# A change to a kernel

A Trainium2 kernel in raw Bass. Each change is traced through the code before it is run; then its result is given, and at the end why.

## The inputs

From the reference program:

~~~python
kernel_name = 'mk_prb_d1_jaxref_r4_d6b382'
~~~

The reference program's inputs, by name, type and shape:

~~~text
L0_attn_x: float32 [4, 1024, 256]
L0_attn_fwd_in_w: float32 [256, 1024]
L0_attn_fwd_conv_w: float32 [512, 4]
L0_attn_fwd_conv_b: float32 [512]
L0_attn_fwd_xproj_w: float32 [512, 48]
L0_attn_fwd_dt_w: float32 [16, 512]
L0_attn_fwd_dt_b: float32 [512]
L0_attn_fwd_A_log: float32 [512, 16]
L0_attn_fwd_Dp: float32 [512]
L0_attn_fwd_out_w: float32 [512, 256]
L0_attn_bwd_in_w: float32 [256, 1024]
L0_attn_bwd_conv_w: float32 [512, 4]
L0_attn_bwd_conv_b: float32 [512]
L0_attn_bwd_xproj_w: float32 [512, 48]
L0_attn_bwd_dt_w: float32 [16, 512]
L0_attn_bwd_dt_b: float32 [512]
L0_attn_bwd_A_log: float32 [512, 16]
L0_attn_bwd_Dp: float32 [512]
L0_attn_bwd_out_w: float32 [512, 256]
L0_ffn_ln_gamma: float32 [256]
L0_ffn_ln_beta: float32 [256]
L0_ffn_router_w: float32 [8, 256]
L0_ffn_w12: float32 [8, 2048, 256]
L0_ffn_w3: float32 [8, 256, 1024]
~~~

## The kernel

This version passes the check below. Parts that the changes do not touch are left out, as marked.

~~~python
from collections import namedtuple
from contextlib import ExitStack
import numpy as np
import concourse.bass as bass
from concourse import mybir
F32 = mybir.dt.float32
I32 = mybir.dt.int32
U32 = mybir.dt.uint32
ALU = mybir.AluOpType
ACT = mybir.ActivationFunctionType
AX_X = mybir.AxisListType.X
P = 128
BATCH, L, D = 4, 1024, 256
# ... lines 14 to 16 left out
NS = 16
RANK = 16
TAPS = 4
HALO = TAPS - 1
H = 512
TT = H // P
TILES = BATCH * L // P
UNITS = 4
DIR = (0, 0, 1, 1)
HALF = (0, 1, 1, 0)
EX, CAP, FF = 8, 1280, 1024
FB = FF // P
CH = 160
CR = CH // 2
ITERS = BATCH * UNITS * TT
SLOTS = EX * CAP
NPI = NS // TT
CLAMP = 10000.0
# ... lines 35 to 42 stand in the diff
HT0 = 4
STEPS = NPI * ET
Iteration = namedtuple("Iteration", "b uu q g epi pro")
PE_AT = dict(xi=-6, conv=(-3, -2), proj=3, v=5, c=5, y=17, z=10, turn=14, out=(16, 16), slots=1, gate=(7, 9, 12, 14),
             up=(8, 11, 13, 15), down=(17, 19, 20, 21), rows=23)
# ... lines 48 to 54 stand in the diff
        def sb(name, shape, dt=F32):
            return ctx.enter_context(nc.sbuf_tensor(name, shape, dt))
        def sem(name):
            return ctx.enter_context(nc.semaphore(name))
# ... lines 59 to 69 stand in the diff
        ps_x = bank("ps_x")
        ps_hT = [bank("ps_hT0"), bank("ps_hT1")]
        ps_m = [bank("ps_m0"), bank("ps_m1")]
# ... lines 73 to 83 left out
        taps = sb("taps", [P, ET * HALO, P])
        negA = [sb(f"negA{d}", [P, NS, ET]) for d in range(2)]
        out_w = [sb(f"out_w{d}", [P, ET, D]) for d in range(2)]
# ... lines 87 to 100 stand in the diff
        h = [hy[:, i * ET * H:(i + 1) * ET * H].rearrange("p (e t) -> p e t", e=ET) for i in range(2)]
        y = [hy[:, (2 + i) * ET * H:(3 + i) * ET * H].rearrange("p (t e) -> p t e", t=TT)
# ... lines 103 to 117 left out
        xnE = sb("xnE", [P, KD, P])
        sz = sb("sz", [P, E])
        yg = sz
# ... lines 121 to 126 stand in the diff
        gs = [sb(f"gs{i}", [P, 2 * CH]) for i in range(2)]
        hm = sb("hm", [P, FB, CH])
        ybT = sb("ybT", [P, KD, CH])
        ybr = sb("ybr", [CR, 2 * D])
        taken = {}
        def view(owner, n):
            at = taken.get(owner.name, 0)
            taken[owner.name] = at + n
            flat = owner[:, :, :].rearrange("p a b -> p (a b)") if len(owner.shape) == 3 else owner[:, :]
            assert at + n <= flat.shape[1]
            return flat[:, at:at + n]
        def tiles_of(ap, n):
            return ap.rearrange("p (t s) -> p t s", t=n)
        xg = [tiles_of(view(hy, GT * D), GT) for _ in range(2)]
        xfg = [tiles_of(view(hy, GT * D), GT) for _ in range(2)]
        spare = wmoe[1]
# ... lines 143 to 150 left out
        ones, below = view(spare, P), view(spare, P)
        rt = tiles_of(view(spare, KD * EX), KD)
# ... lines 153 to 170 stand in the diff
                                                        sem("s_slot"),
                                                        [sem(f"s_scat{i}") for i in range(SCATTERS)])
        s_places = sem("s_places")
        SCATTERED = 16 * 2 * (TILES // SCATTERS)
        a_ready, scan_done, b_ready = sem("a_ready"), sem("scan_done"), sem("b_ready")
        ht_ready, stt_done, saved, bbc_in = sem("ht_ready"), sem("stt_done"), sem("saved"), sem("bbc_in")
        xnp_in, xi_mm, xi_sb, halo = sem("xnp_in"), sem("xi_mm"), sem("xi_sb"), sem("halo")
        tap_now, tap = sem("tap_now"), sem("tap")
        taps_made, taps_out, taps_in = sem("taps_made"), sem("taps_out"), sem("taps_in")
        halo0, th_done, u2_done, proj_mm = sem("halo0"), sem("th_done"), sem("u2_done"), sem("proj_mm")
        c_mm, c_done = sem("c_mm"), sem("c_done")
        proj_sb, bT_out, v_mm, sp_step = sem("proj_sb"), sem("bT_out"), sem("v_mm"), sem("sp_step")
        d_done, du_done, yi_mm, yi_done = sem("d_done"), sem("du_done"), sem("yi_mm"), sem("yi_done")
        xne_in, z_mm, tz_done, sz_done = sem("xne_in"), sem("z_mm"), sem("tz_done"), sem("sz_done")
        yg_done, ygT_mm, ygT_sb, o_mm, o_sb, o_out = (sem("yg_done"), sem("ygT_mm"), sem("ygT_sb"), sem("o_mm"),
                                                      sem("o_sb"), sem("o_out"))
# ... lines 187 to 198 stand in the diff
            def held(s, value):
                eng.wait_ge(s, value)
                eng.sem_inc(gates[name], 1)
# ... lines 202 to 221 left out
        def at(b, uu, q):
# ... lines 223 to 228 left out
            first, last = (isinstance(b, int) and b == n for n in (0, BATCH - 1))
            return Iteration(b, uu, q, g, not (first and uu == 0), not (last and uu == UNITS - 1))
        def due(step, s, before, now, after):
            return (before, now, after)[1 - step // STEPS] if step % STEPS == s else None
        def first_g(b, uu):
            return b * (UNITS * TT) + uu * TT
        def order(d, q):
            return q if d == 0 else (TT - 1) - q
        def token_tile(b, uu, tt):
            return (b + uu // UNITS) * (L // P) + (HALF[uu % UNITS] * TT) + tt
        def pro_tt(uu, q):
            return order(DIR[uu % UNITS], q)
        def epi_tt(uu, q):
            return order(DIR[(uu + 2) % UNITS], q)
        block = ctx.enter_context(nc.Block())
        @block.sync
# ... lines 245 to 251 stand in the diff
            def load_x(group, i):
                eng.dma_start(xg[i], x[bass.ds(group * GT, GT)].rearrange("t p d -> p t d")).then_inc(s_x[i], 16)
# ... lines 254 to 270 left out
            eng.wait_ge(taps_made, 1)
            eng.dma_start(taps_d[1], taps[:].rearrange("p k t -> p (k t)")).then_inc(taps_out, 16)
# ... lines 273 to 282 stand in the diff
                              w12T[bass.ds(e, 1), :, bass.ds(part * f, f)].rearrange("a (k p) f -> p (a k) f", p=P))\
                   .then_inc(w_in[i], 16)
# ... lines 285 to 287 left out
            def first_pair(k2, last):
                for i in range(2):
                    for t in range(GT):
                        k = k2 * (2 * GT) + (i * GT + t)
                        held(s_lnTs, k + 1)
                        eng.dma_start(xnT_d[bass.ds(k, 1)].rearrange("a p k t -> p (a k t)"),
# ... lines 294 to 301 stand in the diff
                eng.wait_ge(s_xst[i], 16 * GT)
            eng.dma_start(xnP[:], xnT_d[token_tile(0, 0, 0)]).then_inc(xnp_in, 16)
# ... lines 304 to 320 left out
            def load_bbc(uu, q, slices):
                held(bT_out, slices * 16)
# ... lines 323 to 344 stand in the diff
                    end = isinstance(q, int) and q == TT - 1
                    if not end:
                        if before:
# ... lines 348 to 360 stand in the diff
                            held(ybT_mm, expert0)
# ... lines 362 to 375 stand in the diff
                    load_bbc(uu + 1, 0, g + 1 + TT)
                if now and not after:
                    held(b_ready, ITERS * 2 * NPI)
                    for i in range(TT):
# ... lines 380 to 416 stand in the diff
                eng.memset(xi[:, :, 0:HALO] if d == 0 else xi[:, :, P:P + HALO], 0.0).then_inc(halo0, 1)
            def move_halo(d, ps):
                held(tap, ps + 1)
                tail, head = xi[:, :, P:P + HALO], xi[:, :, 0:HALO]
                src, dst = (tail, head) if d == 0 else (head, tail)
# ... lines 422 to 430 stand in the diff
                part = bass.ds(tt * P, P)
                eng.tensor_tensor(duT[uu % 2][:, half, part], dT[uu % 2][:, half, part], u2[:, half, :], ALU.mult)\
                   .then_inc(du_done, 1)
            def gate_y(uu, q, es, unit_end):
# ... lines 435 to 437 left out
                eng.tensor_tensor(yg[:], y[uu % 2][:, bass.ds(tt, 1), :].rearrange("p a e -> p (a e)"), sz[:],
                                  ALU.mult).then_inc(yg_done, 1)
            def times_gate(g, i):
# ... lines 441 to 444 left out
                eng.tensor_tensor(hm[:, 2 * i:2 * i + 2, :].rearrange("p f c -> p (f c)"), tu[i % 2][:], gs[i % 2][:],
                                  ALU.mult).then_inc(hm_done, 1)
            zero_halo(0)
            def make_taps(d):
                diagonal = ident.rearrange("p (a t) -> p a t", a=1).broadcast_to([P, ET * HALO, P])
                for e in range(ET):
                    weight = cv_w[d][:, e, 0:HALO].rearrange("p (k a) -> p k a", a=1).broadcast_to([P, HALO, P])
# ... lines 452 to 486 stand in the diff
                        n, half = j // 2, j % 2
# ... lines 488 to 491 left out
                        eng.tensor_tensor(bm[j % 2][:], duT[uu % 2][:, 2 * half:2 * half + 2, :],
                                          bbc[:, bass.ds(q % 2, 1), n, :].broadcast_to([P, 2, H]),
                                          ALU.mult).then_inc(b_ready, 1)
                    if j == 0 and before:
                        save(before, NPI - 1)
# ... lines 497 to 502 stand in the diff
                            times_gate(it.g, i)
                    it = due(2 * POOL_AT["halo"], *near)
# ... lines 505 to 510 left out
                    for i, step in enumerate(POOL_AT["du"]):
                        it = due(2 * step, *near)
                        if it and it.pro:
                            make_du((it.uu + 1) % UNITS, it.q, it.g + TT, i)
                    it = due(2 * POOL_AT["gated"], *near)
# ... lines 516 to 537 stand in the diff
            def transposed(k, i, t, first):
# ... lines 539 to 542 left out
                eng.activation(lnT[t % 2], ps_hT[t % 2][:, :], ACT.Copy).then_inc(s_lnTs, 1)
            def first_pair(k2, first):
                for i in range(2):
                    grp = k2 * 2 + i
                    for r in range(2):
                        held(s_var, grp * 2 + (r + 1))
                        eng.activation(sd, ve, ACT.Sqrt).then_inc(s_sd, 1)
                        if not (first and i == 0):
                            for t in (2 * r, 2 * r + 1):
                                transposed((grp - 1) * GT + t, i, t, first and i == 1 and t < 2)
# ... lines 553 to 569 left out
            def tanh_conv(ps):
                held(tap, ps + 1)
                held(u2_done, ps)
                eng.activation(th[:], cv, ACT.Tanh, scale=0.5).then_inc(th_done, 1)
# ... lines 574 to 598 left out
            def y_init(uu, q, ps, es):
# ... lines 600 to 602 left out
                eng.activation(y[uu % 2][:, bass.ds(pro_tt(uu, q), 1), :].rearrange("p a e -> p (a e)"),
                               ps_q[:, :], ACT.Copy).then_inc(yi_done, 1)
            def tanh_z(es):
                held(z_mm, es + 1)
                held(ygT_mm, es)
                eng.activation(sz[:], ps_q[:, :], ACT.Tanh, scale=0.5).then_inc(tz_done, 1)
            def ygT_out(es):
                held(ygT_mm, es + 1)
                held(o_out, es * 16)
                eng.activation(ygT[:], ps_q[:, :], ACT.Copy, scale=0.5).then_inc(ygT_sb, 1)
            def o_out_sb(es):
                held(o_mm, es + 1)
                eng.activation(o_sbuf, ps_q[:, 0:D], ACT.Copy).then_inc(o_sb, 1)
# ... lines 616 to 620 left out
            def tanh_g(g, i):
# ... lines 622 to 624 left out
                eng.activation(tg[i % 2][:], ps_m[0][:, 0:2 * CH], ACT.Tanh, scale=0.5).then_inc(tg_done, 1)
                eng.activation(gs[i % 2][:], ps_m[0][:, 0:2 * CH], ACT.Copy, scale=0.5).then_inc(gs_done, 1)
            def ybT_out(g):
                held(ybT_mm, g + 1)
                held(ybr_mm, g)
                eng.activation(ybT[:], ps_m[0][:, 0:KD * CH].rearrange("p (k c) -> p k c", k=KD), ACT.Copy)\
# ... lines 631 to 638 stand in the diff
            eng.wait_ge(s_dif, 1)
            eng.activation(ev[:, 0, :], ev[:, 1, :], ACT.Exp).then_inc(s_exp, 1)
            eng.wait_ge(s_w, 16 * 16)
            for d in range(2):
                eng.activation(negA[d][:], negA[d][:], ACT.Exp).then_inc(s_neg, 1)
            eng.wait_ge(s_neg, 2)
            for d in range(2):
                eng.activation(negA[d][:], negA[d][:], ACT.Copy, scale=-1.0).then_inc(s_neg, 1)
            eng.wait_ge(s_neg, 4)
# ... lines 648 to 658 left out
            def iteration(before, now, after):
                if now and isinstance(now.q, int) and now.q == 0:
                    held(d_done, now.g + TT)
                for s in range(STEPS):
                    if now:
                        b, uu, q, g, _, _ = now
# ... lines 665 to 670 left out
                        eng.activation(ex_of(s)[:, :], dT[uu % 2][:, e, :], ACT.Exp,
                                       scale=negA[DIR[uu]][:, bass.ds(q * NPI + n, 1), e]).then_inc(a_ready, 1)
                    near = [s, before, now, after]
# ... lines 674 to 720 left out
            for q in range(TT):
                held(z_mm, ITERS - TT + q + 1)
                eng.activation(end_sz[q], end_bank[q][:, :], ACT.Tanh, scale=0.5).then_inc(tz_done, 1)
            for q in range(TT):
                held(ygT_mm, ITERS - TT + q + 1)
                eng.activation(end_ygT[q], end_bank[q][:, :], ACT.Copy, scale=0.5).then_inc(ygT_sb, 1)
            for q in range(TT):
                held(o_mm, ITERS - TT + q + 1)
# ... lines 729 to 741 stand in the diff
                    eng.wait_ge(s_xf, grp + 1)
                    for t in range(GT):
                        k = grp * GT + t
                        if not (first and i == 0 and t < 2):
                            eng.wait_ge(s_lnTs, k - 1)
                        for j, src in enumerate((xg[i], xfg[i])):
                            for c in range(KD):
                                o = (j * KD + c) * P
                                ins = eng.transpose(ps_hT[t % 2][:, o:o + P], src[:, t, c * P:(c + 1) * P], ident)
                        ins.then_inc(s_lnT, 1)
                        if not (first and i == 0 and t == 0):
                            logits(grp * GT + (t - 1), (t + 1) % 2)
# ... lines 754 to 807 left out
            def y_start(d, ps, es):
                eng.wait_ge(d_done, ps + 1)
                if es is not None:
                    eng.wait_ge(o_sb, es + 1)
# ... lines 812 to 815 left out
            def z_in(d, es, pro):
                eng.wait_ge(xne_in, es * 16 + 16)
                if pro:
                    eng.wait_ge(d_done, es + (2 * TT + 1))
                eng.wait_ge(o_sb, es)
# ... lines 821 to 824 left out
            def yg_turn(es):
                eng.wait_ge(sz_done, es + 1)
                eng.wait_ge(yg_done, es + 1)
# ... lines 828 to 830 left out
            def out_proj(d, es, i):
                if i == 0:
                    eng.wait_ge(ygT_sb, es + 1)
                for e in (2 * i, 2 * i + 1):
                    ins = eng.matmul(ps_q[:, 0:D], ygT[:, e * P:(e + 1) * P], out_w[d][:, e, :],
                                     start=(e == 0), stop=(e == ET - 1))
# ... lines 837 to 843 stand in the diff
                        o = k * CH + j * CR
                        ins = eng.transpose(ps_m[1][:, o:o + CR], xbr[:, j, k * P:(k + 1) * P], ident[0:CR, 0:CR])
                ins.then_inc(xbT_mm, 1)
            def gate_or_up(w, g, i, up):
# ... lines 848 to 852 left out
                else:
                    eng.wait_ge(tu_done, g * 4 + i)
                    if i == 0:
                        eng.wait_ge(ybr_sb, g)
# ... lines 857 to 862 left out
            def down(w, g, i):
# ... lines 864 to 871 left out
                if i == 3:
                    ins.then_inc(ybT_mm, 1)
            def rows_turn(g):
                eng.wait_ge(ybT_sb, g + 1)
                eng.wait_ge(xbT_sb, min(g + 2, ITERS) if isinstance(g, int) else g + 2)
# ... lines 877 to 910 left out
            def iteration(before, now, after):
                if now and now.uu % 2 == 0 and isinstance(now.q, int) and now.q == 0:
                    held(w_in[now.uu // 2], now.b * (32 * FB) + 32 * FB)
                for s in range(STEPS):
# ... lines 915 to 917 left out
                    near = [s, before, now, after]
# ... lines 919 to 956 left out
                    if it and it.pro:
                        first = isinstance(it.g, int) and it.g == 0
# ... lines 959 to 967 left out
            eng.wait_ge(xne_in, 16 * ITERS)
            eng.wait_ge(o_sb, ITERS - TT)
            eng.wait_ge(yi_done, ITERS)
            eng.wait_ge(c_done, ITERS)
            eng.wait_ge(scan_done, ITERS * NPI * ET + SCAN0)
# ... lines 973 to 977 left out
            for q in range(TT):
                eng.wait_ge(sz_done, ITERS - TT + q + 1)
                eng.wait_ge(yg_done, ITERS - TT + q + 1)
# ... lines 981 to 983 left out
            for q in range(TT):
                eng.wait_ge(ygT_sb, ITERS - TT + q + 1)
# ... lines 986 to 988 left out
                ins.then_inc(o_mm, 1)
# ... lines 990 to 996 stand in the diff
                    ins.then_inc(s_step, 1)
                    count[0] += 1
                    eng.wait_ge(s_step, base + count[0])
                return step, count
            LN_STEPS = 15
            def inverse_root(src, r, grp, step):
# ... lines 1003 to 1009 left out
                eng.tensor_scalar(ve, mv[:, :, 1], EPS, None, ALU.add).then_inc(s_var, 1)
                eng.wait_ge(s_sd, grp * 2 + (r + 1))
# ... lines 1012 to 1016 left out
            def first_pair(k2, first):
                for i in range(2):
                    grp = k2 * 2 + i
                    step, count = stepper(grp * LN_STEPS)
                    eng.wait_ge(s_x[i], k2 * 16 + 16)
                    inverse_root(xg[i], 0, grp, step)
                    for t in range(GT):
                        ins = eng.tensor_scalar(xg[i][:, t, :], xg[i][:, t, :], mv[:, t, 0:1], rs[:, t:t + 1],
                                                ALU.subtract, ALU.mult)
                    step(ins)
# ... lines 1027 to 1033 stand in the diff
                                                       op1=ALU.mult)
                    ins.then_inc(s_scaled, 1)
                    eng.wait_ge(s_scaled, grp + 1)
                    for t in range(GT):
                        ins = eng.scalar_tensor_tensor(out=xfg[i][:, t, :], in0=xfg[i][:, t, :],
                                                       scalar=rs[:, t:t + 1], in1=bet, op0=ALU.mult,
                                                       op1=ALU.add)
                    ins.then_inc(s_xf, 1)
            GROUPS = TILES // GT
# ... lines 1043 to 1045 left out
            def make_u2(ps):
                eng.wait_ge(th_done, ps + 1)
                eng.wait_ge(yi_mm, ps)
                eng.wait_ge(du_done, 2 * ps)
                eng.scalar_tensor_tensor(out=u2[:], in0=th[:], scalar=1.0, in1=cv, op0=ALU.add,
# ... lines 1051 to 1059 stand in the diff
                                         in1=sp[:], op0=ALU.max, op1=ALU.add).then_inc(d_done, 1)
            def silu_z(es):
                eng.wait_ge(tz_done, es + 1)
                eng.scalar_tensor_tensor(out=sz[:], in0=sz[:], scalar=1.0, in1=ps_q[:, :], op0=ALU.add,
                                         op1=ALU.mult).then_inc(sz_done, 1)
            def times_up(g, i):
                eng.wait_ge(tg_done, g * 4 + (i + 1))
                eng.wait_ge(u_mm, g * 4 + (i + 1))
                eng.scalar_tensor_tensor(out=tu[i % 2][:], in0=tg[i % 2][:], scalar=1.0, in1=ps_m[1][:, 0:2 * CH],
                                         op0=ALU.add, op1=ALU.mult).then_inc(tu_done, 1)
            def keep_halo(ps):
                eng.wait_ge(tap, ps + 1)
                eng.tensor_copy(xi[:, :, 0:HALO], xi[:, :, P:P + HALO]).then_inc(halo, 1)
            eng.wait_ge(s_w, 16 * 16)
            keep_halo(0)
            step, _ = stepper(GROUPS * LN_STEPS)
# ... lines 1076 to 1091 left out
            eng.tensor_tensor(both, oh[0], oh[1], ALU.add).then_inc(s_places, 1)
# ... lines 1093 to 1102 left out
            for k in range(2):
                step(eng.tensor_tensor(prod, pos, oh[k], ALU.mult))
# ... lines 1105 to 1119 stand in the diff
                    ins = eng.tensor_scalar(diag[d][:, e, :], ident, dp[d][:, e:e + 1], 0.5, ALU.mult, ALU.mult)
            ins.then_inc(s_diag, 1)
            for ps in range(TT):
                if ps:
                    keep_halo(ps)
                    make_u2(ps)
# ... lines 1126 to 1135 stand in the diff
                s = n * ET + e
                flip = slice(None) if DIR[it.uu] == 0 else slice(None, None, -1)
# ... lines 1138 to 1148 left out
            def add_state(it, n, tt):
# ... lines 1150 to 1155 left out
                eng.wait_ge(stt_done, it.g * 16 + (k + 1))
                eng.scalar_tensor_tensor(out=y[par][:, tt, :], in0=ps_hT[tt % 2][:, :],
                                         scalar=c_t[par][:, tt, bass.ds(it.q * NPI + n, 1)],
                                         in1=y[par][:, tt, :], op0=ALU.mult, op1=ALU.add)\
                   .then_inc(stt_done, 1)
            def iteration(before, now, after):
                for s in range(STEPS):
# ... lines 1163 to 1167 left out
                    near = [s, before, now, after]
# ... lines 1169 to 1182 left out
            for q in range(TT):
# ... lines 1184 to 1206 stand in the diff
        return np.ascontiguousarray(a.reshape(ET, P, -1).transpose(1, 0, 2))
    pre = {k: np.asarray(v) for k, v in inputs.items()}
    got = {
        "x": pre["L0_attn_x"].reshape(TILES, P, D),
        "ln_g": pre["L0_ffn_ln_gamma"],
        "ln_b": pre["L0_ffn_ln_beta"],
# ... lines 1213 to 1219 stand in the diff
        w = {k: pre[f"L0_attn_{name}_{k}"] for k in
             ("in_w", "conv_w", "conv_b", "xproj_w", "dt_w", "dt_b", "A_log", "Dp", "out_w")}
# ... lines 1222 to 1235 left out
def kernel(**inputs):
    import concourse.bacc as _bacc
    from concourse.bass_utils import run_bass_kernel_spmd as _run
    nc = _bacc.Bacc("TRN2", target_bir_lowering=False, num_devices=1)
    arrays, aps = {}, {}
# ... lines 1241 to 1249 stand in the diff
~~~

## The check

Each version is built for the chip and then run in the instruction-level simulator with its race detector on. The run must end, and the outputs must be finite and agree with the reference within bounds. A version can fail by a data race, a semaphore race, a deadlock, NaN or inf, wrong values, a read of memory that it has not written, or a refusal by the build. The simulator fills memory that was never written with NaN and refuses most reads of bytes that still belong to an earlier tile. The race detector takes semaphore waits and drains, with what follows from them, as order. Queue order serves between TensorE's matmuls and transposes, except in the row-tile case below; on another engine it does not order a compute instruction's write after an earlier compute instruction's read, whatever the distance. It also counts as data races, when nothing orders them, two engines on one PSUM bank and 32-partition quadrant, reads included; two matmuls from different row tiles of one tiling mode into one bank and quadrant; and two Pool instructions in which different Q7 cores both read or both write the same 16 partitions, the cores being counted from each operand's start partition. A wait on an engine's compute instruction covers its earlier compute instructions. Most reads of SBUF or PSUM bytes last written under another tensor's name are refused, padding included.

## Change 1, to the kernel above

~~~diff
--- before.py
+++ after.py
@@ -35,8 +35,8 @@
 EPS = 1e-5
 BROW = RANK + NS
 GT = 4
-ZR = SLOTS // (2 * P * (TILES // GT))
-RING = 4
+TOKENS = TILES * P
+SR = SLOTS // P
 SCATTERS = 4
 SCAN0 = 2
 STT0 = 4
@@ -48,7 +48,7 @@
 ACT_AT = dict(xi=-5, conv=-3, tanh=2, proj=4, c=6, softplus=6, log=7, y=18, z=11, turn=15, out=17,
               slots=2, gate=(8, 10, 13, 15), down=22, rows=24, third=9)
 DVE_AT = dict(u2=2, delta=9, z=12, up=(9, 12, 14, 16))
-POOL_AT = dict(halo=0, du=(6, 6), gated=7, hidden=(6, 7, 8, 9))
+POOL_AT = dict(gather=-3, accum=9, scatter=13, halo=0, du=(6, 6), gated=7, hidden=(6, 7, 8, 9))
 def mixed_block(nc, x, ln_g, ln_b, routerT, w12T, w3T, mamba, const, out):
     ctx = ExitStack()
     with ctx:
@@ -59,11 +59,10 @@
         def dram(name, shape):
             return nc.dram_tensor(name, shape, F32).ap()
         xnT_d = dram("xnT_d", (TILES, P, KD, P))
-        xb_d = dram("xb_d", (SLOTS, D))
-        yb_d = dram("yb_d", (SLOTS, D))
+        xf_d = dram("xf_d", (TOKENS + CH, D))
+        table_d = nc.dram_tensor("table_d", (SLOTS, 2), I32).ap()
         bT_d = dram("bT_d", (2, NS, H))
         taps_d = dram("taps_d", (2, P, ET * HALO * P))
-        yd_d = dram("yd_d", (2, TILES, P, D))
         def bank(name):
             return ctx.enter_context(nc.psum_tensor(name, [P, 512], F32))
         ps_a = [bank("ps_a0"), bank("ps_a1")]
@@ -87,14 +86,10 @@
         wmoe = [sb(f"wmoe{i}", [P, KD * 2 * FF + FB * D]) for i in range(2)]
         w12 = [w[:, 0:KD * 2 * FF].rearrange("p (k f) -> p k f", k=KD) for w in wmoe]
         w3 = [w[:, KD * 2 * FF:].rearrange("p (j n) -> p j n", j=FB) for w in wmoe]
-        gate_w = sb("gate_w", [P, 2, TILES])
-        slot_sc = sb("slot_sc", [P, 2, TILES], I32)
-        slot_ga = sb("slot_ga", [P, 2, TILES], I32)
         big = sb("big", [P, 2 * NPI * H + 2 * ET * H])
         bbc = big[:, 0:2 * NPI * H].rearrange("p (a n t) -> p a n t", a=2, n=NPI)
         odd = [big[:, o:o + ET * H].rearrange("p (e t) -> p e t", e=ET)
                for o in (2 * NPI * H, 2 * NPI * H + ET * H)]
-        xf_all = big[:, 0:TILES * D].rearrange("p (t d) -> p t d", t=TILES)
         dT = [sb("dT0", [P, ET, H])[:, :, :], odd[0]]
         duT = [sb("duT0", [P, ET, H])[:, :, :], odd[1]]
         hy = sb("hy", [P, 2 * ET * H + 2 * TT * E])
@@ -121,6 +116,8 @@
         ygT = sb("ygT", [P, E])
         o_sbuf = ygT[:, 0:D]
         xbr = sb("xbr", [CR, 2, D])
+        from_row = sb("from_row", [CR, 2, 2], I32)
+        to_row = sb("to_row", [CR, 2, 2], I32)
         xbT = sb("xbT", [P, KD, CH])
         tg = [sb(f"tg{i}", [P, 2 * CH]) for i in range(2)]
         tu = tg
@@ -153,18 +150,21 @@
         ixf, slf, kp = [tiles_of(view(spare, 2 * TILES), 2) for _ in range(3)]
         ev = tiles_of(view(spare, 2 * TILES), 2)
         rsum = view(spare, TILES)
-        fin = [[view(wmoe[0], D) for _ in range(3)] for _ in range(RING)]
-        fga = [[view(wmoe[0], D) for _ in range(2)] for _ in range(RING)]
-        fo = [view(wmoe[0], D) for _ in range(RING)]
+        blank = view(spare, SR * 2).bitcast(I32).rearrange("p (r c) -> p r c", c=2)
+        ids = view(spare, SR + TILES)
+        slot_sc = tiles_of(view(spare, 2 * TILES).bitcast(I32), 2)
+        entry = view(spare, 4 * TILES).bitcast(I32).rearrange("p (k t c) -> p k t c", k=2, c=2)
         end_bank = [ps_q, ps_x, ps_a[0], ps_a[1]]
         end_xn = [big[:, q * D:(q + 1) * D].rearrange("p (k t) -> p k t", k=KD) for q in range(TT)]
         end_sz = [dT[0][:, q, :] for q in range(TT)]
         end_ygT = [duT[0][:, q, :] for q in range(TT)]
         end_o = [big[:, (TT + q) * D:(TT + q + 1) * D] for q in range(TT)]
         s_const, s_w = sem("s_const"), sem("s_w")
-        s_zero, s_zfill, s_neg, s_diag, s_mem = sem("s_zero"), sem("s_zfill"), sem("s_neg"), sem("s_diag"), sem("s_mem")
+        s_zero, s_blank, s_neg, s_diag, s_mem = sem("s_zero"), sem("s_blank"), sem("s_neg"), sem("s_diag"), sem("s_mem")
+        s_rows, s_base = sem("s_rows"), sem("s_base")
         s_x = [sem("s_x0"), sem("s_x1")]
-        s_var, s_sd, s_step, s_xf, s_xfc = sem("s_var"), sem("s_sd"), sem("s_step"), sem("s_xf"), sem("s_xfc")
+        s_var, s_sd, s_step, s_xf = sem("s_var"), sem("s_sd"), sem("s_step"), sem("s_xf")
+        s_xfst = [sem("s_xfst0"), sem("s_xfst1")]
         s_lnT, s_lnTs, s_lg = sem("s_lnT"), sem("s_lnTs"), sem("s_lg")
         s_xst = [sem("s_xst0"), sem("s_xst1")]
         s_scaled, s_cum, s_dif, s_exp, s_slot, s_scat = (sem("s_scaled"), sem("s_cum"), sem("s_dif"), sem("s_exp"),
@@ -187,12 +187,9 @@
         w_in = [sem("w_in0"), sem("w_in1")]
         xb_in, xbT_mm, xbT_sb, g_mm, u_mm = sem("xb_in"), sem("xbT_mm"), sem("xbT_sb"), sem("g_mm"), sem("u_mm")
         tg_done, gs_done, tu_done, hm_done = sem("tg_done"), sem("gs_done"), sem("tu_done"), sem("hm_done")
+        from_in, to_in = sem("from_in"), sem("to_in")
         ybT_mm, ybT_sb, ybr_mm, ybr_sb, yb_out = (sem("ybT_mm"), sem("ybT_sb"), sem("ybr_mm"), sem("ybr_sb"),
                                                   sem("yb_out"))
-        f_in = [sem(f"f_in{i}") for i in range(RING)]
-        f_ga = [sem(f"f_ga{i}") for i in range(RING)]
-        f_dve = sem("f_dve")
-        f_out = [sem(f"f_out{i}") for i in range(RING)]
         gates = {"sp": sem("gate_sp"), "pool": sem("gate_pool"), "act": sem("gate_act"),
                  "dve": sem("gate_dve"), "pe": sem("gate_pe")}
         def holder(eng, name):
@@ -245,7 +242,8 @@
         def _(eng):
             held = holder(eng, "sp")
             eng.dma_start(cst[:, :], const[:, 0:P + EX]).then_inc(s_const, 16)
-            eng.dma_start(below, const[:, P + EX:]).then_inc(s_const, 16)
+            eng.dma_start(below, const[:, P + EX:2 * P + EX]).then_inc(s_const, 16)
+            eng.dma_start(ids, const[:, 2 * P + EX:]).then_inc(s_const, 16)
             eng.dma_start(gam, ln_g.partition_broadcast(P)).then_inc(s_const, 16)
             eng.dma_start(bet, ln_b.partition_broadcast(P)).then_inc(s_const, 16)
             eng.dma_start(rt, routerT.rearrange("(k p) e -> p k e", p=P)).then_inc(s_const, 16)
@@ -273,10 +271,9 @@
             eng.wait_ge(taps_made, 2)
             eng.dma_start(taps_d[0], taps[:].rearrange("p k t -> p (k t)")).then_inc(taps_out, 16)
             eng.wait_ge(s_zero, 1)
-            zrows = xb_d.rearrange("(c p r) d -> c p (r d)", p=P, r=ZR)
-            def fill_zeros(c):
-                eng.dma_start(zrows[bass.ds(c, 1)].rearrange("a p n -> p (a n)"),
-                              duT[0].rearrange("p e t -> p (e t)")[:, 0:ZR * D]).then_inc(s_zfill, 16)
+            for rows in (xf_d, out):
+                eng.dma_start(rows[TOKENS:TOKENS + CH].rearrange("(p j) d -> p (j d)", j=2), duT[0][0:CR, 0, :])\
+                   .then_inc(s_rows, 16)
             def load_expert_part(e, i, part):
                 f = 2 * FF // FB
                 eng.dma_start(w12[i][:, :, bass.ds(part * f, f)],
@@ -294,8 +291,9 @@
                                       lnT[t % 2][:, 0:D]).then_inc(s_xst[t % 2], 16)
                     if not last:
                         load_x(k2 * 2 + (i + 2), i)
-                    fill_zeros(k2 * 4 + 2 * i)
-                    fill_zeros(k2 * 4 + (2 * i + 1))
+                    held(s_xf, k2 * 2 + (i + 1))
+                    eng.dma_start(xf_d[bass.ds((k2 * 2 + i) * (GT * P), GT * P)]
+                                  .rearrange("(t p) d -> p t d", p=P), xfg[i]).then_inc(s_xfst[i], 16)
                     load_expert_part(0, 0, k2 * 2 + i)
             first_pair(0, False)
             for i in range(2):
@@ -323,22 +321,28 @@
                 rows = bT_d[uu % 2][bass.ds(q * NPI, NPI), :].rearrange("(a n) t -> a (n t)", a=1)
                 eng.dma_start(bbc[:, bass.ds(q % 2, 1)].rearrange("p a n t -> p (a n t)"),
                               rows.broadcast_to([P, NPI * H])).then_inc(bbc_in, 16)
-            def load_slots(g, previous):
-                held(xbT_mm, previous)
-                eng.dma_start(xbr[:], xb_d[bass.ds(g * CH, CH)].rearrange("(j p) d -> p j d", p=CR))\
-                   .then_inc(xb_in, 16)
-            def store_epi(b, uu, q, es):
-                held(o_sb, es + 1)
-                eng.dma_start(yd_d[DIR[uu % UNITS]][bass.ds(token_tile(b, uu, epi_tt(uu, q)), 1)]
-                              .rearrange("a p d -> p (a d)"), o_sbuf).then_inc(o_out, 16)
+            def load_from(g):
+                held(xb_in, g * 32)
+                eng.dma_start(from_row[:], table_d[bass.ds(g * CH, CH)].rearrange("(p j) c -> p j c", j=2))\
+                   .then_inc(from_in, 16)
+            def load_to(g):
+                held(yb_out, g * 32)
+                eng.dma_start(to_row[:], table_d[bass.ds(g * CH, CH)].rearrange("(p j) c -> p j c", j=2))\
+                   .then_inc(to_in, 16)
+            eng.wait_ge(s_slot, 1)
+            eng.dma_start(table_d.rearrange("(p r) c -> p (r c)", p=P), blank.rearrange("p r c -> p (r c)"))\
+               .then_inc(s_blank, 16)
             for q in range(TT):
                 load_pro(0, (q + 1) // TT, (q + 1) % TT, q + 1)
                 store_b(0, q, q)
-            eng.wait_ge(s_scat[0], SCATTERED)
             load_bbc(0, 0, TT)
-            for i in range(1, SCATTERS):
+            for i in range(SCATTERS):
                 eng.wait_ge(s_scat[i], SCATTERED)
-            load_slots(0, 0)
+            load_from(0)
+            load_to(0)
+            for t in range(0, TILES, GT):
+                eng.dma_start(out[t * P:(t + GT) * P].rearrange("(t p) d -> t p d", p=P), x[t:t + GT])\
+                   .then_inc(s_base, 16)
             def iteration(before, now, after):
                 if now:
                     b, uu, q, g, _, _ = now
@@ -348,13 +352,11 @@
                             held(b_ready, g * (2 * NPI))
                         held(bbc_in, g * 16 + 16)
                         load_bbc(uu, q + 1, first_g(b, uu) + TT)
-                if before and before.epi:
-                    store_epi(before.b, before.uu - 1, before.q, before.g - TT)
                 if now and after and after.pro:
                     load_pro(after.b, after.uu + 1, after.q, after.g + TT)
                 if now:
                     if after:
-                        load_slots(g + 1, g + 1)
+                        load_from(g + 1)
                     if not (isinstance(b, int) and b == BATCH - 1 and uu >= 2):
                         expert0 = first_g(b, uu - uu % 2)
                         if not (isinstance(expert0, int) and expert0 == 0):
@@ -362,14 +364,12 @@
                         load_expert_part(b * 2 + (uu // 2 + 1), 1 - uu // 2, (uu % 2) * TT + q)
                     if after and after.epi:
                         load_epi(after.b, after.uu - 1, after.q, after.g - TT)
-                if before:
-                    held(ybr_sb, before.g + 1)
-                    eng.dma_start(yb_d[bass.ds(before.g * CH, CH)].rearrange("(j p) d -> p j d", p=CR),
-                                  ybr[:].rearrange("p (j d) -> p j d", j=2)).then_inc(yb_out, 16)
                 if now and now.pro:
                     store_b(uu + 1, q, g + TT)
                 if now and end and now.pro and uu % 2 == 0:
                     load_taps(DIR[(uu + 2) % UNITS], g + TT + 1)
+                if before and now:
+                    load_to(now.g)
                 if now and end and now.pro:
                     held(b_ready, g * (2 * NPI))
                     held(bbc_in, g * 16 + 16)
@@ -380,37 +380,12 @@
                         tile = token_tile(BATCH - 1, UNITS - 1, epi_tt(UNITS - 1, i))
                         eng.dma_start(end_xn[i], xnT_d[tile]).then_inc(xne_in, 16)
             run(eng, iteration)
-            def store_result(t, i):
-                held(f_dve, t * 4 + 4)
-                eng.dma_start(out[bass.ds(t, 1)].rearrange("a p d -> p (a d)"), fo[i]).then_inc(f_out[i], 16)
-            def last_tile(k, i, first):
-                t = k * RING + i
-                if not first:
-                    store_result(t - RING, i)
-                eng.dma_start(fin[i][0], x[bass.ds(t, 1)].rearrange("a p d -> p (a d)")).then_inc(f_in[i], 16)
-                for d in range(2):
-                    eng.dma_start(fin[i][1 + d], yd_d[d][bass.ds(t, 1)].rearrange("a p d -> p (a d)"))\
-                       .then_inc(f_in[i], 16)
-            eng.wait_ge(ybT_mm, first_g(BATCH - 1, 2))
-            eng.wait_ge(o_out, 16 * (ITERS - TT))
-            for i in range(RING):
-                last_tile(0, i, True)
-            early = (BATCH - 1) * (L // P) // RING
-            with eng.Fori(1, early) as k:
-                for i in range(RING):
-                    last_tile(k, i, False)
+            eng.wait_ge(yb_out, 32 * ITERS)
             eng.wait_ge(o_out, 16 * ITERS)
-            for k in range(early, TILES // RING):
-                for i in range(RING):
-                    last_tile(k, i, False)
-            for i in range(RING):
-                store_result(TILES - RING + i, i)
-            for i in range(RING):
-                eng.wait_ge(f_out[i], 16 * (TILES // RING))
         @block.gpsimd
         def _(eng):
             held = holder(eng, "pool")
-            eng.memset(duT[0], 0.0).then_inc(s_zero, 1)
+            eng.memset(duT[0][0:CR, 0, :], 0.0).then_inc(s_zero, 1)
             eng.memset(ones, 1.0).then_inc(s_mem, 1)
             eng.memset(dtT, 1.0).then_inc(s_mem, 1)
             def zero_halo(d):
@@ -422,9 +397,6 @@
                 eng.tensor_copy(dst, src).then_inc(halo, 1)
             def make_du(uu, q, ps, i):
                 half = slice(2 * i, 2 * i + 2)
-                if isinstance(ps, int) and ps == TT and i == 0:
-                    for part in range(SCATTERS):
-                        eng.wait_ge(s_scat[part], SCATTERED)
                 held(d_done, ps + 1)
                 held(u2_done, ps + 1)
                 tt = pro_tt(uu, q)
@@ -452,35 +424,52 @@
                     ins = eng.tensor_tensor(taps[:, e * HALO:(e + 1) * HALO, :], diagonal[:, 0:HALO, :], weight,
                                             ALU.mult)
                 ins.then_inc(taps_made, 1)
-            eng.wait_ge(s_const, 16 * 5)
+            eng.wait_ge(s_const, 16 * 6)
             eng.wait_ge(s_w, 16 * 16)
             make_taps(1)
             eng.wait_ge(taps_out, 16)
             make_taps(0)
-            def first_pair(k2):
-                for i in range(2):
-                    grp = k2 * 2 + i
-                    held(s_xf, grp + 1)
-                    eng.tensor_copy(xf_all[:, bass.ds(grp * GT, GT), :], xfg[i]).then_inc(s_xfc, 1)
-            with eng.Fori(0, TILES // (2 * GT)) as k2:
-                first_pair(k2)
-            eng.wait_ge(s_slot, 1)
-            eng.wait_ge(s_xfc, TILES // GT)
-            eng.wait_ge(s_zfill, 16 * (SLOTS // (P * ZR)))
+            eng.wait_ge(s_exp, 2)
+            eng.wait_ge(s_blank, 16)
             for part in range(SCATTERS):
                 for t in range(part * TILES // SCATTERS, (part + 1) * TILES // SCATTERS):
                     for k in range(2):
-                        eng.indirect_dma_start(xb_d, bass.IndirectOffsetOnAxis(ap=slot_sc[:, k, t:t + 1], axis=0),
-                                               xf_all[:, t, :], None, bounds_check=SLOTS - 1, oob_is_err=False)\
+                        eng.indirect_dma_start(table_d, bass.IndirectOffsetOnAxis(ap=slot_sc[:, k, t:t + 1], axis=0),
+                                               entry[:, k, t, :], None, bounds_check=SLOTS - 1, oob_is_err=False)\
                            .then_inc(s_scat[part], 16)
             def save(it, n):
                 held(scan_done, it.g * 16 + (4 * n + 4 + SCAN0))
                 col = H - 1 if DIR[it.uu] == 0 else 0
                 eng.tensor_copy(state[:, bass.ds(it.q * NPI + n, 1), :],
                                 h[n % 2][:, :, col:col + 1].rearrange("p e a -> p a e")).then_inc(saved, 1)
+            def gather_rows(g):
+                held(from_in, g * 16 + 16)
+                held(xbT_mm, g)
+                for j in range(2):
+                    eng.indirect_dma_start(xbr[:, j, :], None, xf_d,
+                                           bass.IndirectOffsetOnAxis(ap=from_row[:, j, 0:1], axis=0)).then_inc(xb_in, 16)
+            def add_rows(g, added):
+                held(ybr_sb, g + 1)
+                held(o_out, added)
+                for j in range(2):
+                    eng.indirect_dma_start(out, bass.IndirectOffsetOnAxis(ap=to_row[:, j, 0:1], axis=0),
+                                           ybr[:, j * D:(j + 1) * D], None, bounds_check=TOKENS + CH - 1,
+                                           compute_op=ALU.add).then_inc(yb_out, 16)
+            def add_tile(b, uu, q, es, added):
+                held(o_sb, es + 1)
+                held(yb_out, added)
+                eng.dma_start(out[bass.ds(token_tile(b, uu, epi_tt(uu, q)) * P, P)], o_sbuf, accum_op=ALU.add)\
+                   .then_inc(o_out, 16)
+            eng.wait_ge(s_rows, 32)
+            for i in range(2):
+                eng.wait_ge(s_xfst[i], 16 * (TILES // (2 * GT)))
+            for part in range(SCATTERS):
+                eng.wait_ge(s_scat[part], SCATTERED)
             def iteration(before, now, after):
                 if now and isinstance(now.q, int) and now.q == 0:
                     held(du_done, 2 * now.g + 2 * TT)
+                    if isinstance(now.g, int) and now.g == 0:
+                        eng.wait_ge(s_base, 16 * (TILES // GT))
                 for j in range(2 * NPI):
                     if now:
                         b, uu, q, g, _, _ = now
@@ -497,6 +486,15 @@
                     if j in (3, 5, 7) and now:
                         save(now, (j - 3) // 2)
                     near = [2 * j, before, now, after]
+                    it = due(2 * POOL_AT["gather"], *near)
+                    if it:
+                        gather_rows(it.g)
+                    it = due(2 * POOL_AT["accum"], *near)
+                    if it and it.epi:
+                        add_tile(it.b, it.uu - 1, it.q, it.g - TT, it.g * 32)
+                    it = due(2 * POOL_AT["scatter"], *near)
+                    if it:
+                        add_rows(it.g, (it.g - TT + 1) * 16 if it.epi else 0)
                     for i, step in enumerate(POOL_AT["hidden"]):
                         it = due(2 * step, *near)
                         if it:
@@ -516,22 +514,16 @@
                     if it and it.epi:
                         gate_y((it.uu - 1) % UNITS, it.q, it.g - TT, first_g(it.b, it.uu) * NS + STT0)
             run(eng, iteration)
-            eng.wait_ge(yb_out, 16 * ITERS)
-            for t in range(TILES):
-                if t == RING:
-                    eng.wait_ge(stt_done, ITERS * NS + STT0)
-                    for q in range(TT):
-                        held(sz_done, ITERS - TT + q + 1)
-                        eng.tensor_tensor(end_sz[q], y[(UNITS - 1) % 2][:, epi_tt(UNITS - 1, q), :], end_sz[q],
-                                          ALU.mult).then_inc(yg_done, 1)
-                if t >= RING:
-                    eng.wait_ge(f_dve, 4 * (t - RING + 1))
-                for k in range(2):
-                    eng.indirect_dma_start(fga[t % RING][k], None, yb_d,
-                                           bass.IndirectOffsetOnAxis(ap=slot_ga[:, k, t:t + 1], axis=0))\
-                       .then_inc(f_ga[t % RING], 16)
-            for i in range(RING):
-                eng.wait_ge(f_ga[i], 32 * (TILES // RING))
+            eng.wait_ge(stt_done, ITERS * NS + STT0)
+            for q in range(TT):
+                held(sz_done, ITERS - TT + q + 1)
+                eng.tensor_tensor(end_sz[q], y[(UNITS - 1) % 2][:, epi_tt(UNITS - 1, q), :], end_sz[q],
+                                  ALU.mult).then_inc(yg_done, 1)
+            eng.wait_ge(yb_out, 32 * ITERS)
+            for q in range(TT):
+                held(o_sb, ITERS - TT + q + 1)
+                tile = token_tile(BATCH - 1, UNITS - 1, epi_tt(UNITS - 1, q))
+                eng.dma_start(out[tile * P:(tile + 1) * P], end_o[q], accum_op=ALU.add).then_inc(o_out, 16)
         @block.scalar
         def _(eng):
             held = holder(eng, "act")
@@ -631,8 +623,13 @@
                    .then_inc(ybT_sb, 1)
             def ybr_out(g):
                 held(ybr_mm, g + 1)
-                held(yb_out, g * 16)
-                eng.activation(ybr[:], ps_m[1][0:CR, :], ACT.Copy).then_inc(ybr_sb, 1)
+                held(yb_out, g * 32)
+                held(to_in, g * 16 + 16)
+                weight = to_row[:].bitcast(F32)
+                for j in range(2):
+                    ins = eng.activation(ybr[:, j * D:(j + 1) * D], ps_m[1][0:CR, j * D:(j + 1) * D], ACT.Copy,
+                                         scale=weight[:, j, 1:2])
+                ins.then_inc(ybr_sb, 1)
             xi_out(0, 0)
             conv_now(0, 0)
             tanh_conv(0)
@@ -729,13 +726,10 @@
                 if q == 0:
                     eng.wait_ge(xne_in, 16 * ITERS)
                 eng.activation(end_o[q], end_bank[q][:, 0:D], ACT.Copy).then_inc(o_sb, 1)
-                held(o_sb, ITERS - TT + q + 1)
-                eng.dma_start(yd_d[DIR[UNITS - 1]][token_tile(BATCH - 1, UNITS - 1, epi_tt(UNITS - 1, q))],
-                              end_o[q]).then_inc(o_out, 16)
         @block.tensor
         def _(eng):
             held = holder(eng, "pe")
-            eng.wait_ge(s_const, 16 * 5)
+            eng.wait_ge(s_const, 16 * 6)
             def first_pair(k2, first):
                 for i in range(2):
                     grp = k2 * 2 + i
@@ -837,7 +831,7 @@
                 if i == 1:
                     ins.then_inc(o_mm, 1)
             def slots_turn(g):
-                eng.wait_ge(xb_in, g * 16 + 16)
+                eng.wait_ge(xb_in, g * 32 + 32)
                 eng.wait_ge(tu_done, g * 4)
                 for k in range(KD):
                     for j in range(2):
@@ -990,7 +984,7 @@
         @block.vector
         def _(eng):
             held = holder(eng, "dve")
-            eng.wait_ge(s_const, 16 * 5)
+            eng.wait_ge(s_const, 16 * 6)
             def stepper(base):
                 count = [0]
                 def step(ins):
@@ -1027,7 +1021,7 @@
                     inverse_root(xg[i], 1, grp, step)
                     assert count[0] == LN_STEPS
                     if not first:
-                        eng.wait_ge(s_xfc, grp - 1)
+                        eng.wait_ge(s_xfst[i], k2 * 16)
                     for t in range(GT):
                         ins = eng.scalar_tensor_tensor(out=xfg[i][:, t, :], in0=xg[i][:, t, :],
                                                        scalar=mv[:, t, 0:1], in1=gam, op0=ALU.subtract,
@@ -1051,9 +1045,6 @@
                                          op1=ALU.mult).then_inc(u2_done, 1)
             def delta(uu, q, ps):
                 held(sp_step, ps * 3 + 3)
-                if isinstance(ps, int) and ps == TT:
-                    for part in range(SCATTERS):
-                        eng.wait_ge(s_scat[part], SCATTERED)
                 tt = pro_tt(uu, q)
                 eng.scalar_tensor_tensor(out=dT[uu % 2][:, :, bass.ds(tt * P, P)],
                                          in0=ps_q[:, :].rearrange("p (e t) -> p e t", e=ET), scalar=0.0,
@@ -1105,15 +1096,19 @@
                 step(eng.tensor_reduce(slf[:, k, :], prod, AX_X, ALU.add))
             step(eng.tensor_scalar(kp, slf, float(CAP), None, ALU.is_lt))
             step(eng.scalar_tensor_tensor(out=slf, in0=ixf, scalar=float(CAP), in1=slf, op0=ALU.mult, op1=ALU.add))
-            step(eng.tensor_scalar(slot_ga[:], slf, float(SLOTS - 1), None, ALU.min))
+            step(eng.tensor_scalar(blank[:, :, 1], ids[:, 0:SR], 0.0, None, ALU.mult))
+            step(eng.tensor_copy(blank[:, :, 0], ids[:, 0:SR]))
+            for k in range(2):
+                step(eng.tensor_copy(entry[:, k, :, 0], ids[:, SR:]))
             step(eng.tensor_scalar(ixf, kp, -2.0 * SLOTS, 2.0 * SLOTS, ALU.mult, ALU.add))
             eng.tensor_tensor(slot_sc[:], slf, ixf, ALU.add).then_inc(s_slot, 1)
             eng.wait_ge(s_exp, 1)
             step(eng.tensor_scalar(rsum, ev[:, 0, :], 1.0, 1e-12, ALU.add, ALU.add))
             step(eng.reciprocal(rsum, rsum))
             step(eng.tensor_tensor(ev[:, 1, :], ev[:, 0, :], rsum, ALU.mult))
-            step(eng.tensor_tensor(gate_w[:, 0, :], rsum, kp[:, 0, :], ALU.mult))
-            step(eng.tensor_tensor(gate_w[:, 1, :], ev[:, 1, :], kp[:, 1, :], ALU.mult))
+            weight = entry[:].bitcast(F32)
+            step(eng.tensor_tensor(weight[:, 0, :, 1], rsum, kp[:, 0, :], ALU.mult))
+            eng.tensor_tensor(weight[:, 1, :, 1], ev[:, 1, :], kp[:, 1, :], ALU.mult).then_inc(s_exp, 1)
             eng.wait_ge(s_w, 16 * 16)
             for d in range(2):
                 for e in range(ET):
@@ -1126,10 +1121,11 @@
                 delta(0, ps, ps)
                 eng.wait_ge(d_done, ps + 1)
                 eng.wait_ge(u2_done, ps + 1)
-                eng.wait_ge(s_zfill, 16 * (SLOTS // (P * ZR)))
+                eng.wait_ge(s_rows, 32)
                 eng.tensor_tensor(duT[0][:, :, ps * P:(ps + 1) * P], dT[0][:, :, ps * P:(ps + 1) * P], u2[:], ALU.mult)\
                    .then_inc(du_done, 2)
-            eng.wait_ge(s_xfc, TILES // GT)
+            for i in range(2):
+                eng.wait_ge(s_xfst[i], 16 * (TILES // (2 * GT)))
             eng.sem_inc(scan_done, SCAN0)
             eng.sem_inc(stt_done, STT0)
             def scan(it, n, e):
@@ -1184,23 +1180,6 @@
                 eng.wait_ge(tz_done, ITERS - TT + q + 1)
                 eng.scalar_tensor_tensor(out=end_sz[q], in0=end_sz[q], scalar=1.0, in1=end_bank[q][:, :], op0=ALU.add,
                                          op1=ALU.mult).then_inc(sz_done, 1)
-            def last_ring(k, first):
-                for i in range(RING):
-                    t = k * RING + i
-                    eng.wait_ge(f_in[i], k * 48 + 48)
-                    if not first:
-                        eng.wait_ge(f_out[i], k * 16)
-                    eng.tensor_tensor(fo[i], fin[i][1], fin[i][2], ALU.add).then_inc(f_dve, 1)
-                    eng.wait_ge(f_dve, t * 4 + 1)
-                    eng.tensor_tensor(fo[i], fo[i], fin[i][0], ALU.add).then_inc(f_dve, 1)
-                    eng.wait_ge(f_ga[i], k * 32 + 32)
-                    for j in range(2):
-                        eng.wait_ge(f_dve, t * 4 + (j + 2))
-                        eng.scalar_tensor_tensor(out=fo[i], in0=fga[i][j], scalar=gate_w[:, j, bass.ds(t, 1)],
-                                                 in1=fo[i], op0=ALU.mult, op1=ALU.add).then_inc(f_dve, 1)
-            last_ring(0, True)
-            with eng.Fori(1, TILES // RING) as k:
-                last_ring(k, False)
 _MAMBA = ("in_w", "conv_w", "conv_b", "xproj", "dt_w", "A_log", "Dp", "out_w")
 def _laid_out(inputs):
     def rows(a):
@@ -1213,7 +1192,9 @@
         "routerT": pre["L0_ffn_router_w"].T,
         "w12T": pre["L0_ffn_w12"].transpose(0, 2, 1),
         "w3T": pre["L0_ffn_w3"].transpose(0, 2, 1),
-        "const": np.concatenate([np.eye(P), np.tile(np.arange(EX), (P, 1)), np.triu(np.ones((P, P)), 1)], 1)
+        "const": np.concatenate([np.eye(P), np.tile(np.arange(EX), (P, 1)), np.triu(np.ones((P, P)), 1),
+                                 TOKENS + np.arange(SLOTS).reshape(P, SR) % CH,
+                                 np.arange(TOKENS).reshape(TILES, P).T], 1)
                    .astype(np.float32),
     }
     for side, name in enumerate(("fwd", "bwd")):
@@ -1241,9 +1222,9 @@
     for name, a in _laid_out(inputs).items():
         arrays[f"in_{name}"] = a
         aps[name] = nc.dram_tensor(f"in_{name}", a.shape, mybir.dt.from_np(a.dtype), kind="ExternalInput").ap()
-    out = nc.dram_tensor("out_0", (TILES, P, D), F32, kind="ExternalOutput").ap()
+    out = nc.dram_tensor("out_0", (TOKENS + CH, D), F32, kind="ExternalOutput").ap()
     mamba = [{k: aps[f"{k}{d}"] for k in _MAMBA} for d in range(2)]
     mixed_block(nc, aps["x"], aps["ln_g"], aps["ln_b"], aps["routerT"], aps["w12T"], aps["w3T"], mamba,
                 aps["const"], out)
     r = _run(nc, [arrays], core_ids=[0])
-    return r.results[0]["out_0"].reshape(BATCH, L, D)
+    return r.results[0]["out_0"][:TOKENS].reshape(BATCH, L, D)
~~~

### Trace

1. The hunks, in order.
 - Constants: TOKENS=4096, SR=80; ZR and RING go. POOL_AT gains gather=-3, accum=9, scatter=13.
 - DRAM: xb_d, yb_d and yd_d go; xf_d (4256,256) and table_d (10240,2) int32 come.
 - SBUF: gate_w, slot_sc, slot_ga, xf_all and the final ring go; from_row and to_row [80,2,2] come; blank, ids, slot_sc and entry are views of wmoe[1].
 - Semaphores: s_blank, s_rows, s_base, s_xfst, from_in and to_in come.
 - SP: a sixth constant, zero rows, xf stores, blank store, table loads, base copy of x into out.
 - Pool: smaller memset, table scatters, row gathers, accumulating adds into out, tail adds.
 - ACT: ybr scaled by to_row. PE: xb_in counts 32 per g. DVE: table build, no final ring.
 - Host: const gets 112 more columns; out gets 160 more rows.

2. Constants. const is 128+8+128+80+32 wide. `below` takes columns 136 to 263, and `ids` takes the last 112 = SR+TILES. Six DMAs increment s_const (cst, below, ids, gam, bet, rt), and the Pool, PE and DVE waits read `16 * 6`. The count agrees.

3. Table contents. `TOKENS + np.arange(SLOTS).reshape(P, SR) % CH` takes the modulo first, so slot s gets dummy row 4096 + s%160. Chunk g covers slots 160g to 160g+159, so its dummies are all different. 1280/160=8, so a chunk lies inside one expert. A token's two choices lie in different experts, so a token occurs at most once in a chunk. Entry column 0 is `ids[:, SR:]` = t*128+p, the right token for partition p. Dropped slots get +20480 in slot_sc, above `bounds_check=SLOTS - 1`, and are skipped. `ids * 0.0` writes integer 0, which also reads as float 0.0.

4. Who writes entry before the scatter reads it? Column 0 is stepped before s_slot. The weights come after `eng.wait_ge(s_exp, 1)`: the first is stepped, the second ends in `.then_inc(s_exp, 1)`. Pool waits `s_exp, 2`. Can ACT's and DVE's increments be confused? DVE's comes only after its own wait for 1, so value 1 is ACT's. blank goes to DRAM after s_slot, and Pool waits `s_blank, 16` before scattering, so the write after write is ordered. All views keep wmoe[1]'s name.

5. wmoe[1] is later overwritten by expert weights. SP passes all four `s_scat` waits of 256 (16*2*8) before `run`. The scatters follow s_blank and s_exp 2, hence the DVE work on ids, blank, entry and ev. Closed.

6. Zero rows. The memset covers duT[0][0:80, 0, :], [80,512]; both DMAs read exactly that as (p j) d with j=2. DVE waits `s_rows, 32` before it writes duT[0], so they have finished reading. No read of the unset remainder is printed.

7. xf stores. SP holds `s_xf, k2*2+(i+1)` and stores 512 rows of xfg[i]. DVE at k2>0 waits `s_xfst[i], k2 * 16`: one store per i per k2, so k2=1 needs 16 and k2=3 needs 48. PE also reads xfg; DVE's `s_x[i]` wait follows load_x, which comes after the s_lnTs holds of that group, so its transposes are finished. h[1] reuses xfg's bytes (2048 to 4095 of hy): DVE waits 64 on each s_xfst before `sem_inc(scan_done, SCAN0)`. Closed.

8. Removed waits. The scatter waits in delta and make_du guarded xf_all in big, where dT[1], duT[1] and bbc lie. xf_all no longer exists, so nothing printed there is live when bbc is loaded. Closed.

9. Does the new SP wait on s_slot before load_pro form a cycle? DVE before s_slot needs keep_halo(0), whose tile is loaded before that wait, and the router matmuls. ACT's order (xi_out(0,0), conv, tanh, then s_dif) fits. PE's order in the prologue is left out, so this closes only as far as printed.

10. Gather timing. STEPS=16, step -6 gives `after` at s=10, j=5. gather_rows(0) needs a call with only `after` set; run is left out. SP's `if now and after` guards fit such a call. The hold on `xbT_mm, g` frees xbr; PE waits 32g+32. load_from(g) holds `xb_in, g*32`, so from_row is free. For g=1: SP in iteration 0 waits 32, from the gather of g=0. No cycle.

11. Adds. accum (18) is before at j=1; scatter (26) is before at j=5. In iteration now=5: add_tile for it.g=4, es=0 holds `yb_out` 128, met by add_rows 0 to 3, the last issued at now=4. add_rows(4) then holds o_out 16, from that add_tile. For it.g=12, es=8 holds yb_out 384; add_rows(11) held o_out 128, so es=7 landed. es 7 and 8 target the same tile, and this chain orders them. The skill's DMA page says another write between an accumulate's read and write is lost; the semaphore chain prevents that. The two adds j=0 and j=1 are unordered, but step 3 makes their rows disjoint (dummies even and odd too).

12. Base values. The eight copies give s_base 128; source and destination are both [4,128,256]. Pool waits in iteration g=0, before add_rows(0) at now=1. This needs the first iteration to have integer g, which the surrounding integer tests presuppose.

13. to_row. load_to(g) holds `yb_out, g*32`, after add_rows(g-1) and ACT's earlier read. SP does so in iteration now=g after its store_b; Pool supplies the count at j=5 of that iteration, without needing the later load_bbc(uu+1). ACT's ybr_out(g) at step 24 holds `to_in, g*16+16` in iteration g+1. Pool sees to_in through ybr_sb. Both halves of ybr are complete at the second's increment. The float32 [80,1] scale in SBUF is the pointer operand form which the Trainium skill's ScalarE page allows; it does not single out Copy.

14. Row order. xbr[p,j] is slot 160g+2p+j, and to_row has the same (p j) order. PE places j at column j*80+p, and ybr[:, j*D:] returns the same j. Consistent, so each row goes back to its own token.

15. Back-pressure. ygT_out(es) holds o_out es*16; for es=g-4 at step 15, add_tile(es-1) was issued at j=1 of that iteration. add_tile itself waits for ACT's output at s=1, and b for s=2 and 3 is made before it. add_rows at j=5 waits for ACT s=8, after PE rows at s=7; b up to s=11 is made first. No cycle.

16. Tail. add_tile covers es 0 to 59 and the end adds 60 to 63, giving o_out 1024. Pool first waits yb_out 2048, whose last add_rows held o_out 960, so every earlier tile add has landed. end_o is read after o_sb. SP waits for both totals. The host drops the 160 dummy rows. Accumulation is issued from Pool, as the skill's DMA page requires.

17. Weighing. No fault follows from the printed lines. The riskiest access is the accumulation into `out` by two streams; `held(yb_out, added)` and `held(o_out, added)` alternate and order it. What remains open is run's first call, PE's unseen prologue order, and the build's view of the Copy scale and accumulate arguments. The forecast is a pass.

Verdict before the run: it passes the check (chance of passing: 77 in 100).

### Result

The version passed the check.

## Why change 1 passed

A near version deadlocked:

~~~text
DeadlockException: Deadlock detected!
simulate(): machine quiescent with 5 timeline(s) still parked — deadlock:
  Core 0: PL waits for SP, SP waits for PL.
  The program has branches, so an instruction said to be still to come may never run.
  Core 0: PL is stuck at I-3009 (EventSemaphore, just before kernel.py:449): from_in (Sem183) is 32 and must be >= 48. SP I-397 (DMACopy, kernel.py:326) would add 16, but comes 5 instructions after I-390, where SP is stuck; 35 more instructions would add to it.
[cut]
~~~

From that version to this one:

~~~diff
--- before.py
+++ after.py
@@ -353,6 +353,4 @@
                         held(bbc_in, g * 16 + 16)
                         load_bbc(uu, q + 1, first_g(b, uu) + TT)
-                if before and now:
-                    load_to(now.g)
                 if now and after and after.pro:
                     load_pro(after.b, after.uu + 1, after.q, after.g + TT)
@@ -371,4 +369,6 @@
                 if now and end and now.pro and uu % 2 == 0:
                     load_taps(DIR[(uu + 2) % UNITS], g + TT + 1)
+                if before and now:
+                    load_to(now.g)
                 if now and end and now.pro:
                     held(b_ready, g * (2 * NPI))
~~~

The riskiest place is SP's issue order around the recycled `to_row`. In Pool's iteration now=1, at j=5, `gather_rows(it.g)` (g=2) stands before `add_rows(it.g)` (g=0). The gather holds `from_in` at 2*16+16 = 48.

In the near version, SP ran `load_to(now.g)` ahead of `load_from(g + 1)`. There `load_to(1)` holds `yb_out` at 32, which only `add_rows(0)` supplies. That add sits behind the gather on Pool, and the gather needs `load_from(2)`, which sits behind SP's wait. This is a cycle.

The message fits: PL is stuck with `from_in` at 32 needing 48, and SP's I-397 would add 16 but comes 5 instructions after the stuck I-390. The cut message does not name SP's semaphore, so `yb_out` is the likely reading.

In this version `load_to(now.g)` follows `load_from(g + 1)` and `store_b`, so the gather is fed first, the add follows, and SP is released. `load_to` still precedes the final `load_bbc(uu + 1, 0, g + 1 + TT)`, which Pool does not need before that add.

The deciding rule comes from the code and message: a wait blocks everything behind it in its engine's instruction stream.

On a chip. No chip run of this version is shown, and a pass in the simulator leaves that open.

The trace in hindsight. Step 13 decided it: it places `load_to` after `store_b` and finds the count supplied at j=5. It leaves out that `gather_rows(2)` stands before `add_rows(0)` at that same j and needs `load_from(2)`. Step 10 checked only `load_from(1)`, so the pair that hung the near version was not tested. Steps 9, 10, 12, 14 and 15 lean on left-out lines: PE's prologue, `run`, `rows_turn` and parts of the iteration bodies. The pass settles for the simulator the doubts about `run`'s first call, the prologue order and the build's acceptance of the Copy scale and accumulate arguments.

To carry over. When a load that reuses a buffer waits for another engine's late consumer, list what that engine issues before the consumer, and check that this queue has already issued everything those instructions need.
